# Reordered waits and splits in the attention pass; separate x landing buffer, merged load semaphore and later high/low splits in the wavelet pass

A Trainium2 kernel in raw Bass, reviewed for correctness before it was run.

## The reference

~~~python
import numpy as np
import jax
import jax.numpy as jnp
def _softmax(x, axis=-1):
    return jax.nn.softmax(x, axis=axis)
def _gelu(x):
    return jax.nn.gelu(x, approximate=True)
def _silu(x):
    return jax.nn.silu(x)
def _sigmoid(x):
    return jax.nn.sigmoid(x)
def _layernorm(x, axis=-1, eps=1e-5):
    m = jnp.mean(x, axis=axis, keepdims=True)
    v = jnp.var(x, axis=axis, keepdims=True)
    return (x - m) / jnp.sqrt(v + eps)
def _scatter_add(tgt, idx, src, axis=0):
    return tgt.at[idx].add(src)
def _segment_sum(src, seg, n):
    return jax.ops.segment_sum(src, seg, n)
kernel_name = 'mk_conv_preact_d2_conv_nchw96_cb91d3'
def setup_inputs(seed: int = 0):
    np.random.seed(seed)
    _w = jnp.asarray
    def _rec_inputs():
        import jax
        import jax.numpy as jnp
        _gk = jax.random.key(seed)
        x = -4.65e-05 + 0.9999 * jax.random.normal(jax.random.fold_in(_gk, 1), (8, 96, 256, 256), jnp.float32)
        return x
    x = _rec_inputs()
    def _L0_conv_setup():
        import jax, jax.numpy as jnp
        import numpy as np
        WS = 16
        NH = 8
        EPS = 1e-06
        BN_EPS = 1e-05
        def _l2norm(t):
            return t / jnp.linalg.norm(t, axis=-2, keepdims=True)
        key = jax.random.key(seed)
        k1, k2, k3 = jax.random.split(key, 3)
        B, C, H, W = (8, 96, 256, 256)
        x = jax.random.normal(k1, (B, C, H, W), dtype=jnp.float32)
        w_qkv = jax.random.normal(k2, (3 * C, C), dtype=jnp.float32) * (1.0 / np.sqrt(C))
        w_proj = jax.random.normal(k3, (C, C), dtype=jnp.float32) * (1.0 / np.sqrt(C))
        gamma = jnp.ones((C,), dtype=jnp.float32)
        beta = jnp.zeros((C,), dtype=jnp.float32)
        return {'x': x, 'w_qkv': w_qkv, 'w_proj': w_proj, 'gamma': gamma, 'beta': beta}
    _L0_conv_all = _L0_conv_setup()
    _L0_conv_in = {k: v for k, v in _L0_conv_all.items() if k in ('w_qkv', 'w_proj', 'gamma', 'beta', )}
    del _L0_conv_all
    def _L1_conv_setup():
        import jax, jax.numpy as jnp
        import numpy as np
        WT_LEVELS = 3
        def haar2d(x):
            a = x[:, :, 0::2, 0::2]
            b = x[:, :, 0::2, 1::2]
            c = x[:, :, 1::2, 0::2]
            d = x[:, :, 1::2, 1::2]
            ll = (a + b + c + d) * 0.5
            lh = (a - b + c - d) * 0.5
            hl = (a + b - c - d) * 0.5
            hh = (a - b - c + d) * 0.5
            return jnp.stack([ll, lh, hl, hh], axis=2)
        def ihaar2d(co):
            ll, lh, hl, hh = (co[:, :, 0], co[:, :, 1], co[:, :, 2], co[:, :, 3])
            a = (ll + lh + hl + hh) * 0.5
            b = (ll - lh + hl - hh) * 0.5
            c = (ll + lh - hl - hh) * 0.5
            d = (ll - lh - hl + hh) * 0.5
            B, C, h, w = ll.shape
            top = jnp.stack([a, b], axis=-1).reshape(B, C, h, 2 * w)
            bot = jnp.stack([c, d], axis=-1).reshape(B, C, h, 2 * w)
            return jnp.stack([top, bot], axis=3).reshape(B, C, 2 * h, 2 * w)
        def dwconv(x, w):
            return jax.lax.conv_general_dilated(x, w, (1, 1), 'SAME', dimension_numbers=('NCHW', 'OIHW', 'NCHW'), feature_group_count=x.shape[1])
        key = jax.random.key(seed)
        ks = jax.random.split(key, 5)
        B, C, H, W, K, L = (8, 96, 224, 224, 5, WT_LEVELS)
        x = jax.random.normal(ks[0], (B, C, H, W), jnp.float32)
        base_w = jax.random.normal(ks[1], (C, 1, K, K), jnp.float32) * 0.1
        base_b = jax.random.normal(ks[2], (C,), jnp.float32) * 0.01
        base_scale = jnp.ones((1, C, 1, 1), jnp.float32)
        wconv_w = jax.random.normal(ks[3], (L, 4 * C, 1, K, K), jnp.float32) * 0.1
        wscale = jnp.full((L, 1, 4 * C, 1, 1), 0.1, jnp.float32)
        return {'x': x, 'base_w': base_w, 'base_b': base_b, 'base_scale': base_scale, 'wconv_w': wconv_w, 'wscale': wscale}
    _L1_conv_all = _L1_conv_setup()
    _L1_conv_in = {k: v for k, v in _L1_conv_all.items() if k in ('base_w', 'base_b', 'base_scale', 'wconv_w', 'wscale', )}
    del _L1_conv_all
    return {
        "x": x,
        "L0_conv_w_qkv": _L0_conv_in["w_qkv"],
        "L0_conv_w_proj": _L0_conv_in["w_proj"],
        "L0_conv_gamma": _L0_conv_in["gamma"],
        "L0_conv_beta": _L0_conv_in["beta"],
        "L1_conv_base_w": _L1_conv_in["base_w"],
        "L1_conv_base_b": _L1_conv_in["base_b"],
        "L1_conv_base_scale": _L1_conv_in["base_scale"],
        "L1_conv_wconv_w": _L1_conv_in["wconv_w"],
        "L1_conv_wscale": _L1_conv_in["wscale"],
    }
def reference(x, L0_conv_w_qkv, L0_conv_w_proj, L0_conv_gamma, L0_conv_beta, L1_conv_base_w, L1_conv_base_b, L1_conv_base_scale, L1_conv_wconv_w, L1_conv_wscale):
    import jax
    import jax.numpy as jnp
    def _L0_conv_ref(x, w_qkv, w_proj, gamma, beta):
        import jax, jax.numpy as jnp
        import numpy as np
        WS = 16
        NH = 8
        EPS = 1e-06
        BN_EPS = 1e-05
        def _l2norm(t):
            return t / jnp.linalg.norm(t, axis=-2, keepdims=True)
        B, C, H, W = x.shape
        ws, nh = (WS, NH)
        d = C // nh
        Hp = (H + ws - 1) // ws * ws
        Wp = (W + ws - 1) // ws * ws
        if (Hp, Wp) != (H, W):
            x = jnp.pad(x, ((0, 0), (0, 0), (0, Hp - H), (0, Wp - W)))
        hh, ww = (Hp // ws, Wp // ws)
        qkv = jnp.einsum('oc,bchw->bohw', w_qkv, x)
        qkv = qkv.reshape(B, 3, nh, d, hh, ws, ww, ws)
        qkv = qkv.transpose(1, 0, 4, 6, 2, 3, 5, 7).reshape(3, B * hh * ww, nh, d, ws * ws)
        q, k, v = (qkv[0], qkv[1], qkv[2])
        q = _l2norm(q).transpose(0, 1, 3, 2)
        k = _l2norm(k)
        ksum = k.sum(axis=-1) + EPS
        tailor = 1.0 / (ws * ws + jnp.einsum('bhnc,bhc->bhn', q, ksum))
        kv = jnp.einsum('bhmn,bhcn->bhmc', k, v)
        attn = jnp.einsum('bhnm,bhmc->bhcn', q, kv)
        attn = attn + v.sum(axis=-1, keepdims=True)
        attn = attn * tailor[:, :, None, :]
        out = attn.reshape(B, hh, ww, nh, d, ws, ws)
        out = out.transpose(0, 3, 4, 1, 5, 2, 6).reshape(B, C, Hp, Wp)
        out = out[:, :, :H, :W]
        y = jnp.einsum('oc,bchw->bohw', w_proj, out)
        mean = y.mean(axis=(0, 2, 3), keepdims=True)
        var = y.var(axis=(0, 2, 3), keepdims=True)
        y = (y - mean) * jax.lax.rsqrt(var + BN_EPS)
        y = y * gamma[None, :, None, None] + beta[None, :, None, None]
        return y
    def _L1_conv_ref(x, base_w, base_b, base_scale, wconv_w, wscale):
        import jax, jax.numpy as jnp
        import numpy as np
        WT_LEVELS = 3
        def haar2d(x):
            a = x[:, :, 0::2, 0::2]
            b = x[:, :, 0::2, 1::2]
            c = x[:, :, 1::2, 0::2]
            d = x[:, :, 1::2, 1::2]
            ll = (a + b + c + d) * 0.5
            lh = (a - b + c - d) * 0.5
            hl = (a + b - c - d) * 0.5
            hh = (a - b - c + d) * 0.5
            return jnp.stack([ll, lh, hl, hh], axis=2)
        def ihaar2d(co):
            ll, lh, hl, hh = (co[:, :, 0], co[:, :, 1], co[:, :, 2], co[:, :, 3])
            a = (ll + lh + hl + hh) * 0.5
            b = (ll - lh + hl - hh) * 0.5
            c = (ll + lh - hl - hh) * 0.5
            d = (ll - lh - hl + hh) * 0.5
            B, C, h, w = ll.shape
            top = jnp.stack([a, b], axis=-1).reshape(B, C, h, 2 * w)
            bot = jnp.stack([c, d], axis=-1).reshape(B, C, h, 2 * w)
            return jnp.stack([top, bot], axis=3).reshape(B, C, 2 * h, 2 * w)
        def dwconv(x, w):
            return jax.lax.conv_general_dilated(x, w, (1, 1), 'SAME', dimension_numbers=('NCHW', 'OIHW', 'NCHW'), feature_group_count=x.shape[1])
        B, C, H, W = x.shape
        cur = x
        level_coeffs = []
        for i in range(WT_LEVELS):
            co = haar2d(cur)
            cur = co[:, :, 0]
            h, w = co.shape[-2:]
            flat = co.reshape(B, C * 4, h, w)
            flat = dwconv(flat, wconv_w[i]) * wscale[i]
            level_coeffs.append(flat.reshape(B, C, 4, h, w))
        next_ll = jnp.zeros_like(level_coeffs[-1][:, :, 0])
        for i in reversed(range(WT_LEVELS)):
            co = level_coeffs[i].at[:, :, 0].add(next_ll)
            next_ll = ihaar2d(co)
        base = dwconv(x, base_w) * base_scale + base_b.reshape(1, C, 1, 1)
        return base + next_ll
    def _gn(v, G=32, eps=1e-5):
        B_, C_, H_, W_ = v.shape
        g = v.reshape(B_, G, C_ // G, H_, W_)
        m = jnp.mean(g, axis=(2, 3, 4), keepdims=True)
        s = jnp.var(g, axis=(2, 3, 4), keepdims=True)
        return ((g - m) / jnp.sqrt(s + eps)).reshape(v.shape)
    def _ln_c(v, eps=1e-6):
        m = jnp.mean(v, axis=1, keepdims=True)
        s = jnp.var(v, axis=1, keepdims=True)
        return (v - m) / jnp.sqrt(s + eps)
    def _ln_t(v, eps=1e-5):
        m = jnp.mean(v, axis=-1, keepdims=True)
        s = jnp.var(v, axis=-1, keepdims=True)
        return (v - m) / jnp.sqrt(s + eps)
    def _to_tokens(v):
        B_, C_, H_, W_ = v.shape
        return v.reshape(B_, C_, H_ * W_).transpose(0, 2, 1)
    def _from_tokens(t, like):
        B_, C_, H_, W_ = like.shape
        return t.transpose(0, 2, 1).reshape(B_, C_, H_, W_)
    x = x + _L0_conv_ref(_gn(x), L0_conv_w_qkv, L0_conv_w_proj, L0_conv_gamma, L0_conv_beta)
    x = x + _L1_conv_ref(_gn(x), L1_conv_base_w, L1_conv_base_b, L1_conv_base_scale, L1_conv_wconv_w, L1_conv_wscale)
    return x
_drawn_inputs = setup_inputs
def setup_inputs(seed=0):
    import zlib
    import numpy as np
    out = dict(_drawn_inputs(seed))
    spreads = {'L0_conv_gamma': (1.0, 0.2),
     'L0_conv_beta': (0.0, 0.1),
     'L1_conv_base_scale': (1.0, 0.2),
     'L1_conv_wscale': (0.10000000149011612, 0.6)}
    factors = {'L1_conv_base_b': 8.0}
    for name, (base, spread) in spreads.items():
        noise = np.random.default_rng([zlib.crc32(name.encode()), seed]).standard_normal(out[name].shape)
        drawn = base * np.exp(spread * noise) if base else spread * noise
        out[name] = jnp.asarray(drawn.astype(out[name].dtype))
    for name, factor in factors.items():
        out[name] = (out[name] * factor).astype(out[name].dtype)
    return out
~~~

## The kernel before

This version passed the check below.

Parts that the change does not touch are left out, as marked.

~~~python
from contextlib import ExitStack
import concourse.bass as bass
from concourse import mybir
F32 = mybir.dt.float32
F32R = mybir.dt.float32r
ALU = mybir.AluOpType
ACT = mybir.ActivationFunctionType
AX = mybir.AxisListType
B, C, H, W = 8, 96, 256, 256
WS, NH = 16, 8
HD = C // NH
GROUPS = 32
ROWS_STRIP = WS
STRIPS_IMG = H // ROWS_STRIP
STRIPS = B * STRIPS_IMG
STRIP = ROWS_STRIP * W
PAIRS = W // WS // 2
WIN = WS * WS
TOK = 2 * WIN
TG = TOK // 128
LAST = STRIPS * PAIRS
STAT = 6
GN_EPS, BN_EPS, K_EPS = 1e-5, 1e-5, 1e-6
TAPS = 5
HALF = W // 2
WROWS = 64
HALO = 4
OROWS = 52
WINDOWS = -(-H // OROWS)
PAIRW = -(-WINDOWS // 2)
IMGS = 4
SETS = B // IMGS
ZW = HALF + 4
# ... lines 34 to 37 left out
NPAR = 2 + 2 * B
# ... lines 39 to 42 left out
def wt_attention_kernel(nc, x, wqkv_t, wp_t, gamma, beta, base_w, base_b, base_scale, wconv, wscale,
                        ident, gmean, head96, head8, keps, down, up, inside, out):
    y_dram = nc.dram_tensor("y_scratch", [B, C, H, W], F32, kind="Internal").ap()
    vec1 = nc.dram_tensor("vec1", [C, NV1 * V1], F32, kind="Internal").ap()
    vec2 = nc.dram_tensor("vec2", [C, NV2 * V2], F32, kind="Internal").ap()
    vec3 = nc.dram_tensor("vec3", [C, NV2 * V2], F32, kind="Internal").ap()
    par_dram = nc.dram_tensor("params", [C, NPAR], F32, kind="Internal").ap()
    x_strips = x.rearrange("b c (s r) w -> b s c (r w)", r=ROWS_STRIP)
    y_strips = y_dram.rearrange("b c (s r) w -> b s c (r w)", r=ROWS_STRIP)
    with ExitStack() as ctx:
        def sb(name, shape):
            return ctx.enter_context(nc.sbuf_tensor(name, shape, F32))
        def sem(name):
            return ctx.enter_context(nc.semaphore(name))
# ... lines 57 to 65 left out
        with ExitStack() as ph:
            xs = ph.enter_context(nc.sbuf_tensor("xs0", [C, 2, STRIP], F32))
            stat_x = ph.enter_context(nc.sbuf_tensor("stat_x", [C, B, 128 * STAT], F32))
            pads = ph.enter_context(nc.sbuf_tensor("pads", [C, NV1 * V1 + 2 * NV2 * V2], F32))
# ... lines 70 to 72 left out
            def ps_(name, shape):
                return ph.enter_context(nc.psum_tensor(name, shape, F32))
            def sem_(name):
                return ph.enter_context(nc.semaphore(name))
            def sb_(name, shape):
                return ph.enter_context(nc.sbuf_tensor(name, shape, F32))
# ... lines 79 to 194 left out
            def _(dve):
# ... lines 196 to 225 left out
                dve.wait_ge(gvars, 1)
                v.tensor_scalar(tot[:], ps_v[:, 0:B], GN_EPS, None, ALU.add).then_inc(veps, 1)
                dve.wait_ge(sd, 1)
                link(v.reciprocal(r0[:], dev[:]))
                link(v.scalar_tensor_tensor(out=nb0[:], in0=gm0[:], scalar=-1.0, in1=r0[:], op0=ALU.mult, op1=ALU.mult))
        until_params = ctx.enter_context(ExitStack())
        stat_y = until_params.enter_context(nc.sbuf_tensor("stat_y", [C, LAST * STAT], F32))
        with ExitStack() as ph:
            xs = ph.enter_context(nc.sbuf_tensor("xs1", [C, 2, STRIP], F32))
            ys = ph.enter_context(nc.sbuf_tensor("ys", [C, 2, STRIP], F32))
            def ps_(name, shape):
                return ph.enter_context(nc.psum_tensor(name, shape, F32))
            def sem_(name):
                return ph.enter_context(nc.semaphore(name))
            def sb_(name, shape):
                return ph.enter_context(nc.sbuf_tensor(name, shape, F32))
            QR = C + NH
            wqkv_sb = sb_("wqkv_sb", [C, 3 * C])
            wqkv_hi, wqkv_lo = (ph.enter_context(nc.sbuf_tensor(n, [C, 3 * C], F32R)) for n in ("wqkv_hi", "wqkv_lo"))
            xn_hi, xn_lo = (ph.enter_context(nc.sbuf_tensor(n, [C, 2, TOK], F32R)) for n in ("xn_hi", "xn_lo"))
# ... lines 246 to 272 left out
            GW = C + 1
# ... lines 274 to 282 left out
            q_ready, kv_ready = sem_("q_ready"), sem_("kv_ready")
            q_copied, qsq_ready, ksq_ready, v_copied = (sem_(n) for n in ("q_copied", "qsq_ready", "ksq_ready", "v_copied"))
            kss_ready, kn_ready, krec_ready, khat_ready = (sem_(n) for n in ("kss_ready", "kn_ready", "krec_ready", "khat_ready"))
            qss_ready, qn_ready = sem_("qss_ready"), sem_("qn_ready")
            g_ready, gm_ready = sem_("g_ready"), sem_("gm_ready")
            den_ready, rden_ready, rdenx_ready = sem_("den_ready"), sem_("rden_ready"), sem_("rdenx_ready")
            num_ready, rb_copied, att_ready = sem_("num_ready"), sem_("rb_copied"), sem_("att_ready")
            y_ready, y_copied, y_counted, xy_counted = (sem_(n) for n in ("y_ready", "y_copied", "y_counted", "xy_counted"))
            xy_summed = sem_("xy_summed")
            y_placed, pool_turn, pe_turn = sem_("y_placed"), sem_("pool_turn"), sem_("pe_turn")
            block = ph.enter_context(nc.Block())
            @block.sync
            def _(sp):
                for dst, src in ((wqkv_sb, wqkv_t), (wp_sb, wp_t), (head96_sb, head96), (head8_sb, head8),
                                 (keps_sb, keps)):
                    sp.dma_start(dst[:], src).then_inc(w_in, 16)
                def load(n, k):
                    b, s = (n // STRIPS_IMG, n % STRIPS_IMG)
                    sp.dma_start(xs[:, k, :], x_strips[bass.ds(b, 1), bass.ds(s, 1)].squeeze()).then_inc(x_in[k], 16)
                def store(n, k):
                    b, s = (n // STRIPS_IMG, n % STRIPS_IMG)
                    sp.dma_start(y_strips[bass.ds(b, 1), bass.ds(s, 1)].squeeze(), ys[:, k, :]).then_inc(y_stored[k], 16)
                for k in range(2):
                    load(k, k)
                with sp.Fori(0, STRIPS // 2 - 1) as m:
                    for k in range(2):
                        sp.wait_ge(xn_ready, (m * 2 + k + 1) * PAIRS)
                        load(m * 2 + (k + 2), k)
                        sp.wait_ge(y_placed, (m * 2 + k + 1) * PAIRS)
                        store(m * 2 + k, k)
                for n in (STRIPS - 2, STRIPS - 1):
                    sp.wait_ge(y_placed, (n + 1) * PAIRS)
                    store(n, n % 2)
                for k in range(2):
                    sp.wait_ge(y_stored[k], 16 * STRIPS // 2)
            @block.scalar
            def _(act):
# ... lines 320 to 327 left out
                def copy_y(n, j, first=False):
                    u = n * PAIRS + j
                    if not first:
                        act.wait_ge(xy_counted, u - 1)
                        act.wait_ge(y_placed, u - 1)
                    act.wait_ge(y_ready, u + 1)
                    s_.activation(yt[:, j % 2, :], ps_y[:], ACT.Copy).then_inc(y_copied, 1)
                def back(n, k, j, d):
                    return (n, k, j - d) if j >= d else (n - 1, 1 - k, j - d + PAIRS)
                def step(n, k, j, first=False, last=False, load_no=None):
# ... lines 338 to 343 left out
                    s_.activation(knorm[:, 1, :], knorm[:, 0, :], ACT.Sqrt).then_inc(kn_ready, 1)
                    if not (first and j < 2):
                        nn, _, jj = back(n, k, j, 2)
                        copy_y(nn, jj, first and j < 4)
                    if not (first and j < 1):
                        copy_den(u - 1)
                    act.wait_ge(q_ready, u + 1)
                    s_.activation(q_sb[0:C, j % 2, :], ps_q[:], ACT.Copy).then_inc(q_copied, 1)
                    s_.activation(qsq[:], ps_q[:], ACT.Square).then_inc(qsq_ready, 1)
                    if not (first and j < 1):
                        spread(u - 1)
                    if j + 2 == PAIRS and not last:
                        act.wait_ge(x_in[1 - k], load_no)
                    if not (first and j < 2):
                        act.wait_ge(xy_counted, u - 1)
                    act.wait_ge(qss_ready, u + 1)
                    s_.activation(q_sb[C:QR, j % 2, :], ps_qn[C:QR, :], ACT.Sqrt).then_inc(qn_ready, 1)
                    if not (first and j < 1):
                        copy_rb(u - 1)
                    if j + 2 < PAIRS:
                        normalise(n, k, j + 2)
                    elif not last:
                        normalise(n + 1, 1 - k, j + 2 - PAIRS)
                def copy_den(u):
                    act.wait_ge(num_ready, u + 1)
                    s_.activation(den_sb[C:QR, :], ps_num[C:QR, :], ACT.Copy).then_inc(den_copied, 1)
                def spread(u):
                    act.wait_ge(rden_ready, u + 1)
                    s_.activation(rden_x[:].rearrange("p g (h c) -> p (g h) c", h=NH),
# ... lines 373 to 399 left out
            def _(pool):
                nc.gpsimd.memset(khat[:, :, C:QR], 1.0).then_inc(ones_set, 1)
                nc.gpsimd.memset(v_sb[:, :, C:C + 1], 1.0).then_inc(ones_set, 1)
                def leading(u, j, first=False):
                    pool.wait_ge(xn_ready, u + 1)
                    if not first:
# ... lines 406 to 408 left out
                def place(n, k, j, stored_no=None):
# ... lines 410 to 414 left out
                    nc.gpsimd.tensor_copy(dst, yt[:, j % 2, :].rearrange("p (g r c) -> p g r c", g=2, r=WS)
                                          ).then_inc(y_placed, 1)
                def strips(m, first=False, last=False):
                    for k in range(2):
# ... lines 419 to 516 left out
            def _(dve):
# ... lines 518 to 521 left out
                def unit_k(u):
# ... lines 523 to 528 left out
                    v.tensor_tensor(khat[:, :, 0:C].rearrange("p g (h c) -> p g h c", c=HD),
                                    ps_kv[:, :, 0:C].rearrange("p g (h c) -> p g h c", c=HD),
                                    knorm[:, 2, :].rearrange("p (g h) -> p g h", g=TG).unsqueeze(3).to_broadcast(
                                        [128, TG, NH, HD]), ALU.mult).then_inc(khat_ready, 1)
                def attend(u):
                    dve.wait_ge(rb_copied, u + 1)
                    v.tensor_tensor(att[:], ps_num[0:C, :], rb_sb[:], ALU.mult).then_inc(att_ready, 1)
                def window_sums(u):
                    dve.wait_ge(g_ready, u + 1)
                    g = ps_g[0:QR, 0:2 * GW].rearrange("p (w c) -> p w c", w=2)
                    v.tensor_tensor(kv_sb[:, :, 0:C], g[:, :, 0:C], head96_sb[:].unsqueeze(1).to_broadcast([QR, 2, C]), ALU.mult)
                    for w in range(2):
                        last = v.scalar_tensor_tensor(out=kv_sb[:, w, C:QR], in0=g[:, w, C:C + 1].to_broadcast([QR, NH]),
                                                      scalar=keps_sb[:], in1=head8_sb[:], op0=ALU.add, op1=ALU.mult)
                    last.then_inc(gm_ready, 1)
                def count_y(u, j):
                    dve.wait_ge(y_copied, u + 1)
                    v.bn_stats(stat_y[:, bass.ds(u * STAT, STAT)], yt[:, j % 2, :]).then_inc(y_counted, 1)
                def count_xy(u, j):
                    v.tensor_tensor_reduce(out=junk[:], in0=yt[:, j % 2, :], in1=xn[:, j % 4, :], scale=1.0, scalar=0.0,
                                           op0=ALU.mult, op1=ALU.add, accum_out=cxy8[:, 0, j:j + 1]
                                           ).then_inc(xy_counted, 1)
                def sum_strip(n):
                    dve.wait_ge(xy_counted, (n + 1) * PAIRS)
                    v.tensor_reduce(cxy_strip[:, bass.ds(n, 1)], cxy8[:, 0, :], AX.X, ALU.add).then_inc(xy_summed, 1)
                def trailing(u, j):
                    dve.wait_ge(xhi_ready, u + 1)
                    v.tensor_tensor(xn_lo[:, j % 2, :], xn[:, j % 4, :], xn_hi[:, j % 2, :].bitcast(F32), ALU.subtract
                                    ).then_inc(xlo_ready, 1)
                def step(u, j, n, first=False, last=False):
                    unit_k(u)
                    if not (last and j == PAIRS - 1):
                        trailing(u + 1, j + 1)
                    if not (first and j < 2):
                        count_y(u - 2, (j - 2) % PAIRS)
                    if not (first and j < 1):
                        invert_den(u - 1)
                    window_sums(u)
                    if not (first and j < 2):
                        count_xy(u - 2, (j - 2) % PAIRS)
                        if j == 1:
                            sum_strip(n - 1)
                            dve.wait_ge(xy_summed, n)
                    if not (first and j < 1):
                        attend(u - 1)
                dve.wait_ge(w_in, 80)
                dve.wait_ge(w_hi, 1)
                v.tensor_tensor(wqkv_lo[:], wqkv_sb[:], wqkv_hi[:].bitcast(F32), ALU.subtract).then_inc(w_split, 1)
                trailing(0, 0)
                for j in range(PAIRS):
                    step(j, j, 0, first=True)
# ... lines 580 to 593 left out
        with ExitStack() as ph:
            def sb_(name, shape):
                return ph.enter_context(nc.sbuf_tensor(name, shape, F32))
            def sem_(name):
                return ph.enter_context(nc.semaphore(name))
# ... lines 599 to 603 left out
            ps_m = ph.enter_context(nc.psum_tensor("ps_m2", [C, 512], F32))
            ps_v = ph.enter_context(nc.psum_tensor("ps_v2", [C, 512], F32))
# ... lines 606 to 626 left out
            def _(dve):
# ... lines 628 to 680 left out
                link(v.reciprocal(r1[:], tmp[:]))
                link(v.tensor_scalar(tmp[:], m1[:], s1[:, 5:6], -1.0, ALU.subtract, ALU.mult))
                tt(par[:, 2 + B:2 + 2 * B], tmp[:], r1[:], ALU.mult)
                link(v.tensor_copy(par[:, 2:2 + B], r1[:]))
                link(v.tensor_copy(par[:, 0:1], s1[:, 4:5]))
                tt(par[:, 1:2], s1[:, 5:6], gb[:, 2:3], ALU.add)
                dve.sem_inc(par_set, 1)
        until_params.close()
        with ExitStack() as ph:
            def ps_(name, shape):
                return ph.enter_context(nc.psum_tensor(name, shape, F32))
            def sem_(name):
                return ph.enter_context(nc.semaphore(name))
            def sb_(name, shape):
                return ph.enter_context(nc.sbuf_tensor(name, shape, F32))
            def sbr_(name, shape):
                return ph.enter_context(nc.sbuf_tensor(name, shape, F32R))
            LO, HI = 1, 0
            x1 = [sb_(f"x1_{g}", [128, PAIRW, IMGS, W]) for g in range(SETS)]
            yb = sb_("yb", [128, PAIRW, IMGS, W])
            ob = sb_("ob", [128, PAIRW, IMGS, W])
            z = sb_("z", [128, WINDOWS, IMGS, HALF])
            zb = [[sbr_(f"zb{g}_{h}", [128, WINDOWS, IMGS, ZW]) for h in range(2)] for g in range(SETS)]
            raw1 = sb_("raw1", [128, 2 * TAPS, WROWS])
            raw2 = sb_("raw2", [128, 2 * TAPS, HALF])
            raw3 = sb_("raw3", [128, 2 * TAPS, HALF])
            mat1 = [[sbr_(f"mat1_{k}_{h}", [128, TAPS, 2 * WROWS]) for h in range(2)] for k in range(2)]
            mat2 = [[sbr_(f"mat2_{k}_{h}", [128, 2, TAPS, HALF]) for h in range(2)] for k in range(2)]
            mat3 = [[sbr_(f"mat3_{k}_{h}", [128, 2, TAPS, HALF]) for h in range(2)] for k in range(2)]
            prm = [sb_(f"prm_{k}", [128, NPAR]) for k in range(2)]
            shift = [sb_(f"shift_{k}", [128, PAIRW, B]) for k in range(2)]
            down_sb = sbr_("down_sb", [128, WINDOWS, HALF])
            up_sb = sbr_("up_sb", [128, WINDOWS, 2 * WROWS])
            inside_sb = sb_("inside_sb", [128, PAIRW])
            ll1 = sb_("ll1", [128, IMGS, HALF])
            in2 = sb_("in2", [128, 2, IMGS, HALF // 2])
            in3 = sb_("in3", [128, 2, IMGS, HALF // 4])
            in2_p = [sbr_(f"in2_{h}", [128, 2, IMGS, HALF // 2 + 4]) for h in range(2)]
            in3_p = [sbr_(f"in3_{h}", [128, 2, IMGS, HALF // 4 + 4]) for h in range(2)]
            next_p = [sbr_(f"next_{h}", [128, IMGS * HALF]) for h in range(2)]
            s3 = sb_("s3", [128, IMGS * HALF // 4])
            up3 = sb_("up3", [128, IMGS * HALF // 4, 2])
            low2 = sb_("low2", [128, IMGS * HALF // 2])
            next_ll = sb_("next_ll", [128, IMGS * HALF // 2, 2])
            ps_w = [ps_(f"ps_w{t}", [128, IMGS * HALF]) for t in range(WINDOWS)]
            ps_ll = ps_("ps_ll", [128, IMGS * HALF])
            ps_2 = ps_("ps_2", [128, 2, IMGS * HALF // 2])
            ps_3 = ps_("ps_3", [128, 2, 256])
            prm_in = [sem_(f"prm_in{k}") for k in range(2)]
            pool_turn, sp_turn = sem_("pool_turn_c"), sem_("sp_turn")
            raw_in, mats_hi, mats_ready = sem_("raw_in"), sem_("mats_hi"), sem_("mats_ready")
            const_in, zeroed = sem_("constc_in"), sem_("zeroed")
            xg_in = [sem_(f"xg_in{g}") for g in range(SETS)]
            y_in, down_set = sem_("y_in"), sem_("down_set")
            z_hi, z_lo, in2_hi, in2_lo, in3_hi, in3_lo, next_hi, next_lo = (
                sem_(n) for n in ("z_hi", "z_lo", "in2_hi", "in2_lo", "in3_hi", "in3_lo", "next_hi", "next_lo"))
            x1_ready, shift_ready, z_act, z_dve = (sem_(n) for n in ("x1_ready", "shift_ready", "z_act", "z_dve"))
            ll_ready, ll_copied, in2_ready, in3_ready = (sem_(n) for n in ("ll_ready", "ll_copied", "in2_ready", "in3_ready"))
            l3_ready, s3_copied, up3_ready, l2_ready, low2_ready, next_ready = (
                sem_(n) for n in ("l3_ready", "s3_copied", "up3_ready", "l2_ready", "low2_ready", "next_ready"))
            win_ready = sem_("win_ready")
            out_ready = sem_("out_ready")
            LEAD = 3 * WINDOWS
            stored = sem_("stored")
            block = ph.enter_context(nc.Block())
            NLOAD = WINDOWS * 16
            NRAW = (4 + 2 + 4) * 16
            def zero_pads(eng):
                for t_ in (*x1, yb, *zb[0], *zb[1], *in2_p, *in3_p):
                    eng.memset(t_[:].bitcast(F32), 0.0).then_inc(zeroed, 1)
            N_ZERO = SETS + 1 + 2 * SETS + 4
            down_raw = z[:, 0:2].rearrange("p t b w -> p (t b w)")[:, 0:WINDOWS * HALF].rearrange(
                "p (t w) -> p t w", t=WINDOWS)
            up_raw = z[:, 2:4].rearrange("p t b w -> p (t b w)")[:, 0:WINDOWS * HALF].rearrange(
                "p (t w) -> p t w", t=WINDOWS)
            @block.sync
            def _(sp):
                for dst, src in ((down_raw, down), (up_raw, up), (inside_sb[:], inside)):
                    sp.dma_start(dst, src).then_inc(const_in, 16)
                def load_prm(c, k):
                    sp.dma_start(prm[k][:], bass.AP(tensor=par_dram.tensor, offset=c * NPAR, ap=[[0, 128], [1, NPAR]])
                                 ).then_inc(prm_in[k], 16)
                def load_raw(c):
                    for ia in range(2):
                        for q in range(2):
                            first = q * WROWS + ia
                            sp.dma_start(raw1[first:first + WROWS - 1:2, :, :],
                                         bass.AP(tensor=vec1.tensor,
                                                 offset=c * (NV1 * V1) + ((2 * ia + q) * 2 * TAPS * V1 + 2),
                                                 ap=[[2, WROWS // 2], [V1, 2 * TAPS], [1, WROWS]])).then_inc(raw_in, 16)
                    for ia in range(2):
                        sp.dma_start(raw2[ia:128:2, :, :],
                                     bass.AP(tensor=vec2.tensor, offset=c * (NV2 * V2) + (ia * 2 * TAPS * V2 + 2),
                                             ap=[[2, HALF // 2], [V2, 2 * TAPS], [1, HALF]])).then_inc(raw_in, 16)
                    for rho in range(4):
                        sp.dma_start(raw3[rho:128:4, :, :],
                                     bass.AP(tensor=vec3.tensor,
                                             offset=c * (NV2 * V2) + (rho // 2 * 2 * TAPS * V2 + 4),
                                             ap=[[4, HALF // 4], [V2, 2 * TAPS], [1, HALF]])).then_inc(raw_in, 16)
                def load(dst, src, c, g, landed):
                    for t in range(WINDOWS):
                        lo, hi, skip = window_rows(t)
                        p = (t % 2) * WROWS + skip
                        sp.dma_start(dst[p:p + hi - lo, t // 2],
                                     src[IMGS * g:IMGS * (g + 1), bass.ds(c, 1), lo:hi, :].rearrange(
                                         "b o h w -> (o h) b w")).then_inc(landed, 16)
                def store(c, g, count):
                    for t in range(WINDOWS):
                        sp.wait_ge(out_ready, count * WINDOWS + (LEAD + t + 1))
                        sp.sem_inc(sp_turn, 1)
                        n = min(OROWS, H - OROWS * t)
                        p = (t % 2) * WROWS + HALO
                        sp.dma_start(out[IMGS * g:IMGS * (g + 1), bass.ds(c, 1), OROWS * t:OROWS * t + n, :].rearrange(
                            "b o h w -> (o h) b w"), ob[p:p + n, t // 2]).then_inc(stored, 16)
                def group(m, k, g, last=False):
                    c = m * 2 + k
                    if not (last and k == 1):
                        sp.wait_ge(x1_ready, m * (4 * PAIRW) + (2 * k + g + 2) * PAIRW)
                        sp.sem_inc(sp_turn, 1)
                        load(yb, y_dram, c + 1, g, y_in)
                    store(c, g, m * 4 + (2 * k + g))
                    if not (last and k == 1):
                        load(x1[g], x, m * 2 + (k + 1), g, xg_in[g])
                sp.wait_ge(zeroed, N_ZERO)
                load_raw(0)
                sp.sem_inc(stored, 16)
                for k in range(2):
                    load_prm(k, k)
                load(yb, y_dram, 0, 0, y_in)
                for g in range(SETS):
                    load(x1[g], x, 0, g, xg_in[g])
                sp.wait_ge(x1_ready, PAIRW)
                load(yb, y_dram, 0, 1, y_in)
                sp.wait_ge(mats_ready, 1)
                load_raw(1)
                with sp.Fori(0, C // 2 - 1) as m:
                    for k in range(2):
                        for g in range(SETS):
                            group(m, k, g)
                            if g == 0:
                                sp.wait_ge(mats_ready, m * 2 + (k + 2))
                                load_raw(m * 2 + (k + 2))
                        load_prm(m * 2 + (k + 2), k)
                for k in range(2):
                    for g in range(SETS):
                        group(C // 2 - 1, k, g, last=True)
                sp.wait_ge(stored, 16 * WINDOWS * C * SETS + 16)
            @block.gpsimd
            def _(pool):
# ... lines 830 to 855 left out
            DVE_T = range(3)
            ACT_T = range(3, WINDOWS)
            N_ACT = WINDOWS + len(ACT_T)
# ... lines 859 to 867 left out
            def _(act):
                def norm(o, i, scale, bias):
                    return nc.scalar.activation(o, i, ACT.Identity, scale=scale, bias=bias)
                def even(m, k, g, ts):
                    act.wait_ge(shift_ready, m * 2 + k + 1)
                    for t in ts:
                        act.wait_ge(x1_ready, m * (4 * PAIRW) + (2 * k + g) * PAIRW + t // 2 + 1)
                        z_ops(norm, k, g, t, 0).then_inc(z_act, 1)
                def odd(k, g):
                    for t in ACT_T:
                        z_ops(norm, k, g, t, 1).then_inc(z_act, 1)
                def leading(qn, g, ts):
                    for t in ts:
                        if t in DVE_T:
                            act.wait_ge(z_dve, qn * len(DVE_T) + t + 1)
                            act.wait_ge(z_act, qn * N_ACT + t + 1)
                        else:
                            act.wait_ge(z_act, qn * N_ACT + (WINDOWS + t - len(DVE_T) + 1))
                        nc.scalar.activation(zb[g][HI][:, t, :, 2:2 + HALF], z[:, t], ACT.Copy).then_inc(z_hi, 1)
                def steps(m, k, g, last):
                    qn = m * 4 + (2 * k + g)
                    m2, k2, g2 = next_group(m, k, g)
                    act.wait_ge(ll_ready, qn + 1)
                    nc.scalar.activation(ll1[:].rearrange("p b w -> p (b w)"), ps_ll[:], ACT.Copy).then_inc(ll_copied, 1)
                    act.wait_ge(in2_ready, qn * 2 + 2)
                    nc.scalar.activation(in2_p[HI][:, :, :, 2:2 + HALF // 2], in2[:], ACT.Copy).then_inc(in2_hi, 1)
                    act.wait_ge(in3_ready, qn + 1)
                    nc.scalar.activation(in3_p[HI][:, :, :, 2:2 + HALF // 4], in3[:], ACT.Copy).then_inc(in3_hi, 1)
                    if not last:
                        even(m2, k2, g2, DVE_T)
                    act.wait_ge(l3_ready, qn + 1)
                    nc.scalar.activation(s3[:], ps_3[:, 0, 0:IMGS * HALF // 4], ACT.Copy).then_inc(s3_copied, 1)
                    if not last:
                        even(m2, k2, g2, ACT_T)
                        odd(k2, g2)
                        leading(qn + 1, g2, DVE_T)
                    act.wait_ge(next_ready, qn + 1)
                    nc.scalar.activation(next_p[HI][:], next_ll[:].rearrange("p n c -> p (n c)"), ACT.Copy
                                         ).then_inc(next_hi, 1)
                    if not last:
                        leading(qn + 1, g2, ACT_T)
                even(0, 0, 0, range(WINDOWS))
                odd(0, 0)
                leading(0, 0, range(WINDOWS))
                pair = groups(steps)
                with act.Fori(0, C // 2 - 1) as m:
                    pair(m)
                pair(C // 2 - 1, True)
            @block.tensor
            def _(pe):
# ... lines 918 to 922 left out
                def steps(m, k, g, last_group):
                    qn = m * 4 + (2 * k + g)
                    pe.wait_ge(z_lo, qn * WINDOWS + WINDOWS)
                    for t in range(WINDOWS):
                        for h in (HI, LO):
                            last = mm(ps_ll[:], down_sb[:, t, :], zb[g][h][:, t, :, 2:2 + HALF], start=t + h == 0,
                                      stop=t + h == WINDOWS)
                    last.then_inc(ll_ready, 1)
                    pe.wait_ge(mats_ready, m * 2 + k + 1)
                    def conv(t):
                        pe.wait_ge(out_ready, qn * WINDOWS + (LEAD + t + 1 - WINDOWS))
                        for d in range(TAPS):
                            split(ps_w[t][:], [mat1[k][h][:, d, :] for h in range(2)],
                                  [zb[g][h][:, t, :, d:d + HALF] for h in range(2)], d == 0, False)
                    def level(ps, mat, src, n):
                        for s in range(2):
                            for d in range(TAPS):
# ... lines 940 to 944 left out
                    pe.wait_ge(in3_lo, qn + 1)
                    level(ps_3, mat3, in3_p, HALF // 4).then_inc(l3_ready, 1)
                    pe.wait_ge(in2_lo, qn + 1)
                    level(ps_2, mat2, in2_p, HALF // 2).then_inc(l2_ready, 1)
                    for t in range(3, WINDOWS):
                        conv(t)
                    pe.wait_ge(next_lo, qn + 1)
                    for t in range(WINDOWS):
                        for h in (HI, LO):
                            last = mm(ps_w[t][:], up_sb[:, t, :], next_p[h][:], start=False, stop=h == LO)
                        last.then_inc(win_ready, 1)
                pe.wait_ge(down_set, 2)
                pe.wait_ge(zeroed, N_ZERO)
                pair = groups(steps)
                with pe.Fori(0, C // 2) as m:
                    pair(m)
            @block.vector
            def _(dve):
                v = nc.vector
                def norm(o, i, scale, bias):
                    return v.tensor_scalar(o, i, scale, bias, ALU.mult, ALU.add)
                def make_x1(m, k, g):
                    qn = m * 4 + (2 * k + g)
                    if g == 0:
                        dve.wait_ge(prm_in[k], m * 16 + 16)
                        v.tensor_tensor(shift[k][:], prm[k][:, 2 + B:2 + 2 * B].unsqueeze(1).to_broadcast([128, PAIRW, B]),
                                        inside_sb[:].unsqueeze(2).to_broadcast([128, PAIRW, B]), ALU.mult
                                        ).then_inc(shift_ready, 1)
                    dve.wait_ge(xg_in[g], m * (2 * NLOAD) + (k + 1) * NLOAD)
                    dve.wait_ge(y_in, qn * NLOAD + NLOAD)
                    for i in range(PAIRW):
                        n = 128 if 2 * i + 1 < WINDOWS else WROWS
                        v.scalar_tensor_tensor(out=x1[g][0:n, i].rearrange("p b w -> p (b w)"),
                                               in0=yb[0:n, i].rearrange("p b w -> p (b w)"), scalar=prm[k][0:n, 0:1],
                                               in1=x1[g][0:n, i].rearrange("p b w -> p (b w)"), op0=ALU.mult, op1=ALU.add
                                               ).then_inc(x1_ready, 1)
                def odd(m, k, g):
                    dve.wait_ge(shift_ready, m * 2 + k + 1)
                    dve.wait_ge(x1_ready, m * (4 * PAIRW) + (2 * k + g + 1) * PAIRW)
                    for t in DVE_T:
                        z_ops(norm, k, g, t, 1).then_inc(z_dve, 1)
                def trailing(qn, g, ts):
                    for t in ts:
                        dve.wait_ge(z_hi, qn * WINDOWS + t + 1)
                        v.tensor_tensor(zb[g][LO][:, t, :, 2:2 + HALF], z[:, t],
                                        zb[g][HI][:, t, :, 2:2 + HALF].bitcast(F32), ALU.subtract).then_inc(z_lo, 1)
                def down_levels(qn):
                    dve.wait_ge(ll_copied, qn + 1)
                    for s, op in enumerate((ALU.add, ALU.subtract)):
                        v.tensor_tensor(in2[:, s], ll1[:, :, 0::2], ll1[:, :, 1::2], op).then_inc(in2_ready, 1)
                    dve.wait_ge(in2_ready, qn * 2 + 2)
                    for s, op in enumerate((ALU.add, ALU.subtract)):
                        last = v.tensor_tensor(in3[:, s], in2[:, 0, :, 0::2], in2[:, 0, :, 1::2], op)
                    last.then_inc(in3_ready, 1)
                    for hi, lo, full, part, n in ((in3_hi, in3_lo, in3, in3_p, HALF // 4),
                                                  (in2_hi, in2_lo, in2, in2_p, HALF // 2)):
                        dve.wait_ge(hi, qn + 1)
                        v.tensor_tensor(part[LO][:, :, :, 2:2 + n], full[:], part[HI][:, :, :, 2:2 + n].bitcast(F32),
                                        ALU.subtract).then_inc(lo, 1)
                def up_levels(qn):
                    n = IMGS * HALF // 4
# ... lines 1006 to 1019 left out
                def finish(qn, k, g):
                    for t in range(WINDOWS):
# ... lines 1022 to 1025 left out
                        for q in range(2):
                            last = v.scalar_tensor_tensor(
                                out=ob[p:p + WROWS, t // 2].rearrange("p b w -> p (b w)")[:, q::2],
                                in0=ps_w[t][q * WROWS:(q + 1) * WROWS, :], scalar=prm[k][p:p + WROWS, 1:2],
                                in1=x1[g][p:p + WROWS, t // 2].rearrange("p b w -> p (b w)")[:, q::2],
                                op0=ALU.add, op1=ALU.add)
                        last.then_inc(out_ready, 1)
                def steps(m, k, g, last):
                    qn = m * 4 + (2 * k + g)
                    m2, k2, g2 = next_group(m, k, g)
                    down_levels(qn)
                    if not last:
                        make_x1(m2, k2, g2)
                        odd(m2, k2, g2)
                    up_levels(qn)
                    if not last:
                        trailing(qn + 1, g2, DVE_T)
                    next_trailing(qn)
                    if not last:
                        trailing(qn + 1, g2, ACT_T)
                    finish(qn, k, g)
                dve.wait_ge(const_in, 48)
                v.tensor_copy(down_sb[:], down_raw).then_inc(down_set, 1)
                v.tensor_copy(up_sb[:], up_raw).then_inc(down_set, 1)
                dve.wait_ge(zeroed, N_ZERO)
                dve.sem_inc(out_ready, LEAD)
                make_x1(0, 0, 0)
                odd(0, 0, 0)
                trailing(0, 0, range(WINDOWS))
                pair = groups(steps)
                with dve.Fori(0, C // 2 - 1) as m:
                    pair(m)
                pair(C // 2 - 1, True)
def kernel(**inputs):
# ... lines 1060 to 1099 left out
    args = [nc.dram_tensor(f"in_{k}", v.shape, mybir.dt.from_np(v.dtype), kind="ExternalInput").ap()
            for k, v in feeds.items()]
    out = nc.dram_tensor("out_0", (B, C, H, W), F32, kind="ExternalOutput").ap()
# ... lines 1103 to 1106 left out
~~~

## The change

In the attention pass the change takes work off the critical chain. VectorE inverts the denominator before it makes the next unit's low part, and ScalarE waits for the x·y sum only just before it overwrites that `xn` slot. In the wavelet pass, x now lands in its own buffer `xb` beside `yb`, so both operands of a group are prefetched together two groups ahead under one semaphore, and `make_x1` writes `x1[g]` from them. The high/low splits of the next group move behind the split of `next_ll`, so TensorE receives `next_p` sooner.

~~~diff
--- before.py
+++ after.py
@@ -288,9 +288,9 @@
             den_ready, rden_ready, rdenx_ready = sem_("den_ready"), sem_("rden_ready"), sem_("rdenx_ready")
             num_ready, rb_copied, att_ready = sem_("num_ready"), sem_("rb_copied"), sem_("att_ready")
             y_ready, y_copied, y_counted, xy_counted = (sem_(n) for n in ("y_ready", "y_copied", "y_counted", "xy_counted"))
             xy_summed = sem_("xy_summed")
-            y_placed, pool_turn, pe_turn = sem_("y_placed"), sem_("pool_turn"), sem_("pe_turn")
+            y_placed, pool_turn, pe_turn, act_turn = (sem_(n) for n in ("y_placed", "pool_turn", "pe_turn", "act_turn"))
             block = ph.enter_context(nc.Block())
             @block.sync
             def _(sp):
                 for dst, src in ((wqkv_sb, wqkv_t), (wp_sb, wp_t), (head96_sb, head96), (head8_sb, head8),
@@ -353,14 +353,15 @@
                     if not (first and j < 1):
                         spread(u - 1)
                     if j + 2 == PAIRS and not last:
                         act.wait_ge(x_in[1 - k], load_no)
-                    if not (first and j < 2):
-                        act.wait_ge(xy_counted, u - 1)
                     act.wait_ge(qss_ready, u + 1)
                     s_.activation(q_sb[C:QR, j % 2, :], ps_qn[C:QR, :], ACT.Sqrt).then_inc(qn_ready, 1)
                     if not (first and j < 1):
                         copy_rb(u - 1)
+                    if not (first and j < 2):
+                        act.wait_ge(xy_counted, u - 1)
+                        act.sem_inc(act_turn, 1)
                     if j + 2 < PAIRS:
                         normalise(n, k, j + 2)
                     elif not last:
                         normalise(n + 1, 1 - k, j + 2 - PAIRS)
@@ -556,14 +557,14 @@
                     v.tensor_tensor(xn_lo[:, j % 2, :], xn[:, j % 4, :], xn_hi[:, j % 2, :].bitcast(F32), ALU.subtract
                                     ).then_inc(xlo_ready, 1)
                 def step(u, j, n, first=False, last=False):
                     unit_k(u)
-                    if not (last and j == PAIRS - 1):
-                        trailing(u + 1, j + 1)
                     if not (first and j < 2):
                         count_y(u - 2, (j - 2) % PAIRS)
                     if not (first and j < 1):
                         invert_den(u - 1)
+                    if not (last and j == PAIRS - 1):
+                        trailing(u + 1, j + 1)
                     window_sums(u)
                     if not (first and j < 2):
                         count_xy(u - 2, (j - 2) % PAIRS)
                         if j == 1:
@@ -696,8 +697,9 @@
             def sbr_(name, shape):
                 return ph.enter_context(nc.sbuf_tensor(name, shape, F32R))
             LO, HI = 1, 0
             x1 = [sb_(f"x1_{g}", [128, PAIRW, IMGS, W]) for g in range(SETS)]
+            xb = sb_("xb", [128, PAIRW, IMGS, W])
             yb = sb_("yb", [128, PAIRW, IMGS, W])
             ob = sb_("ob", [128, PAIRW, IMGS, W])
             z = sb_("z", [128, WINDOWS, IMGS, HALF])
             zb = [[sbr_(f"zb{g}_{h}", [128, WINDOWS, IMGS, ZW]) for h in range(2)] for g in range(SETS)]
@@ -729,10 +731,9 @@
             prm_in = [sem_(f"prm_in{k}") for k in range(2)]
             pool_turn, sp_turn = sem_("pool_turn_c"), sem_("sp_turn")
             raw_in, mats_hi, mats_ready = sem_("raw_in"), sem_("mats_hi"), sem_("mats_ready")
             const_in, zeroed = sem_("constc_in"), sem_("zeroed")
-            xg_in = [sem_(f"xg_in{g}") for g in range(SETS)]
-            y_in, down_set = sem_("y_in"), sem_("down_set")
+            xy_in, down_set = sem_("xy_in"), sem_("down_set")
             z_hi, z_lo, in2_hi, in2_lo, in3_hi, in3_lo, next_hi, next_lo = (
                 sem_(n) for n in ("z_hi", "z_lo", "in2_hi", "in2_lo", "in3_hi", "in3_lo", "next_hi", "next_lo"))
             x1_ready, shift_ready, z_act, z_dve = (sem_(n) for n in ("x1_ready", "shift_ready", "z_act", "z_dve"))
             ll_ready, ll_copied, in2_ready, in3_ready = (sem_(n) for n in ("ll_ready", "ll_copied", "in2_ready", "in3_ready"))
@@ -742,14 +743,14 @@
             out_ready = sem_("out_ready")
             LEAD = 3 * WINDOWS
             stored = sem_("stored")
             block = ph.enter_context(nc.Block())
-            NLOAD = WINDOWS * 16
+            NLOAD = 2 * WINDOWS * 16
             NRAW = (4 + 2 + 4) * 16
             def zero_pads(eng):
-                for t_ in (*x1, yb, *zb[0], *zb[1], *in2_p, *in3_p):
+                for t_ in (xb, yb, *zb[0], *zb[1], *in2_p, *in3_p):
                     eng.memset(t_[:].bitcast(F32), 0.0).then_inc(zeroed, 1)
-            N_ZERO = SETS + 1 + 2 * SETS + 4
+            N_ZERO = 2 + 2 * SETS + 4
             down_raw = z[:, 0:2].rearrange("p t b w -> p (t b w)")[:, 0:WINDOWS * HALF].rearrange(
                 "p (t w) -> p t w", t=WINDOWS)
             up_raw = z[:, 2:4].rearrange("p t b w -> p (t b w)")[:, 0:WINDOWS * HALF].rearrange(
                 "p (t w) -> p t w", t=WINDOWS)
@@ -776,15 +777,16 @@
                         sp.dma_start(raw3[rho:128:4, :, :],
                                      bass.AP(tensor=vec3.tensor,
                                              offset=c * (NV2 * V2) + (rho // 2 * 2 * TAPS * V2 + 4),
                                              ap=[[4, HALF // 4], [V2, 2 * TAPS], [1, HALF]])).then_inc(raw_in, 16)
-                def load(dst, src, c, g, landed):
+                def load(c, g):
                     for t in range(WINDOWS):
                         lo, hi, skip = window_rows(t)
                         p = (t % 2) * WROWS + skip
-                        sp.dma_start(dst[p:p + hi - lo, t // 2],
-                                     src[IMGS * g:IMGS * (g + 1), bass.ds(c, 1), lo:hi, :].rearrange(
-                                         "b o h w -> (o h) b w")).then_inc(landed, 16)
+                        for dst, src in ((xb, x), (yb, y_dram)):
+                            sp.dma_start(dst[p:p + hi - lo, t // 2],
+                                         src[IMGS * g:IMGS * (g + 1), bass.ds(c, 1), lo:hi, :].rearrange(
+                                             "b o h w -> (o h) b w")).then_inc(xy_in, 16)
                 def store(c, g, count):
                     for t in range(WINDOWS):
                         sp.wait_ge(out_ready, count * WINDOWS + (LEAD + t + 1))
                         sp.sem_inc(sp_turn, 1)
@@ -796,22 +798,18 @@
                     c = m * 2 + k
                     if not (last and k == 1):
                         sp.wait_ge(x1_ready, m * (4 * PAIRW) + (2 * k + g + 2) * PAIRW)
                         sp.sem_inc(sp_turn, 1)
-                        load(yb, y_dram, c + 1, g, y_in)
+                        load(c + 1, g)
                     store(c, g, m * 4 + (2 * k + g))
-                    if not (last and k == 1):
-                        load(x1[g], x, m * 2 + (k + 1), g, xg_in[g])
                 sp.wait_ge(zeroed, N_ZERO)
                 load_raw(0)
                 sp.sem_inc(stored, 16)
                 for k in range(2):
                     load_prm(k, k)
-                load(yb, y_dram, 0, 0, y_in)
-                for g in range(SETS):
-                    load(x1[g], x, 0, g, xg_in[g])
+                load(0, 0)
                 sp.wait_ge(x1_ready, PAIRW)
-                load(yb, y_dram, 0, 1, y_in)
+                load(0, 1)
                 sp.wait_ge(mats_ready, 1)
                 load_raw(1)
                 with sp.Fori(0, C // 2 - 1) as m:
                     for k in range(2):
@@ -899,14 +897,13 @@
                     nc.scalar.activation(s3[:], ps_3[:, 0, 0:IMGS * HALF // 4], ACT.Copy).then_inc(s3_copied, 1)
                     if not last:
                         even(m2, k2, g2, ACT_T)
                         odd(k2, g2)
-                        leading(qn + 1, g2, DVE_T)
                     act.wait_ge(next_ready, qn + 1)
                     nc.scalar.activation(next_p[HI][:], next_ll[:].rearrange("p n c -> p (n c)"), ACT.Copy
                                          ).then_inc(next_hi, 1)
                     if not last:
-                        leading(qn + 1, g2, ACT_T)
+                        leading(qn + 1, g2, range(WINDOWS))
                 even(0, 0, 0, range(WINDOWS))
                 odd(0, 0)
                 leading(0, 0, range(WINDOWS))
                 pair = groups(steps)
@@ -969,15 +966,14 @@
                         dve.wait_ge(prm_in[k], m * 16 + 16)
                         v.tensor_tensor(shift[k][:], prm[k][:, 2 + B:2 + 2 * B].unsqueeze(1).to_broadcast([128, PAIRW, B]),
                                         inside_sb[:].unsqueeze(2).to_broadcast([128, PAIRW, B]), ALU.mult
                                         ).then_inc(shift_ready, 1)
-                    dve.wait_ge(xg_in[g], m * (2 * NLOAD) + (k + 1) * NLOAD)
-                    dve.wait_ge(y_in, qn * NLOAD + NLOAD)
+                    dve.wait_ge(xy_in, qn * NLOAD + NLOAD)
                     for i in range(PAIRW):
                         n = 128 if 2 * i + 1 < WINDOWS else WROWS
                         v.scalar_tensor_tensor(out=x1[g][0:n, i].rearrange("p b w -> p (b w)"),
                                                in0=yb[0:n, i].rearrange("p b w -> p (b w)"), scalar=prm[k][0:n, 0:1],
-                                               in1=x1[g][0:n, i].rearrange("p b w -> p (b w)"), op0=ALU.mult, op1=ALU.add
+                                               in1=xb[0:n, i].rearrange("p b w -> p (b w)"), op0=ALU.mult, op1=ALU.add
                                                ).then_inc(x1_ready, 1)
                 def odd(m, k, g):
                     dve.wait_ge(shift_ready, m * 2 + k + 1)
                     dve.wait_ge(x1_ready, m * (4 * PAIRW) + (2 * k + g + 1) * PAIRW)
@@ -1037,13 +1033,11 @@
                     if not last:
                         make_x1(m2, k2, g2)
                         odd(m2, k2, g2)
                     up_levels(qn)
-                    if not last:
-                        trailing(qn + 1, g2, DVE_T)
                     next_trailing(qn)
                     if not last:
-                        trailing(qn + 1, g2, ACT_T)
+                        trailing(qn + 1, g2, range(WINDOWS))
                     finish(qn, k, g)
                 dve.wait_ge(const_in, 48)
                 v.tensor_copy(down_sb[:], down_raw).then_inc(down_set, 1)
                 v.tensor_copy(up_sb[:], up_raw).then_inc(down_set, 1)
~~~

## The check

The check is the build for the chip, then a run in the instruction-level simulator with its race detector on. The run must end, and the outputs must be finite and agree with the reference within bounds. The ways it can end:

A. it passes
B. a data race: two accesses to the same memory (SBUF, PSUM or DRAM) that nothing orders, a PSUM bank conflict among them
C. a semaphore race: a wait that different increments can meet, or an increment or clear that is not ordered with a wait and can change what the wait sees
D. deadlock or hang: instructions wait on each other for ever, whether the build finds the cycle, the simulator stops, or the run times out
E. NaN or inf turns up in an output or on the way
F. wrong values: finite, but they differ from the reference by more than the check allows
G. a read of memory that was never written or still holds another tile's data, or an access out of bounds
H. the build refuses the kernel: no space, an operand or instruction that the hardware rules do not allow, or a check of the builder such as low-precision accumulation
I. the chip stops the program with an error

## The review, before the run

**xb and yb, DMA against VectorE.** Load 0 is issued at the start and load 1 after `sp.wait_ge(x1_ready, PAIRW)`. `group` qn issues load qn+2 after `x1_ready >= (qn+2)*PAIRW`, which means `make_x1(qn+1)` has finished reading both buffers. `make_x1(qn)` waits `xy_in >= qn*NLOAD + NLOAD`. One load is 5 windows × 2 DMAs × 16 = 160, which equals the new `NLOAD`. Load qn+1 cannot start before that wait has passed, so no later increment can meet it. Loads 0 to 191 are all issued, since the last two groups skip theirs. The final count is 30720, against about 15400 on the largest counters before.

**x1[g], no longer a DMA target.** `make_x1(qn+1)` overwrites what group qn-1 used.
- ScalarE's reads for qn-1 reach VectorE through `z_act`, then `leading`, then the `z_hi` waits in `trailing(qn-1)`.
- VectorE's own reads in `finish(qn-1)` come earlier in its queue, and `dve.wait_ge(in2_ready, qn * 2 + 2)` lies between those reads and the new write.

**Uninitialised data.** `x1` is no longer zeroed, but `make_x1` writes 128 partitions for pairs 0 and 1 and 64 for pair 2. Window 4 sits at partitions 0–63 of pair 2, so the unwritten half should not be read; `z_ops` is not shown, but `finish` reads by `p:p+WROWS`. Rows outside the image stay zero because `xb` and `yb` are zeroed whole and no DMA writes them. The zeroed tensors are 2+4+4 = 10 and `N_ZERO` is 2+4+4 = 10.

**Moved splits in the wavelet pass.** ScalarE now runs `next_hi` and then `leading` over five windows; VectorE runs `next_trailing` and then `trailing` over five. The orders match. `z_hi` and `z_lo` still rise by five per group in window order, and `z_act` still by seven. TensorE needs `z_lo(qn+1)` only in its next group, so no cycle forms. `zb[g2]` was last read by TensorE in qn-1, which the `l3_ready` and `l2_ready` waits cover.

**Space.** The wavelet pass per partition:
- `x1`, `xb`, `yb`, `ob`: 61440 B
- `z`: 10240; `zb`: 42240
- raw: 12800; mats: 51200
- the rest: about 26 KB

The total is about 203.9 KB. The Trainium skill's SBUF page gives about 208 KiB usable, 212992 B. That leaves about 9 KB for the outer tensors in lines 57–65, which look like small per-channel vectors.

**Attention pass, ScalarE.** The `xy_counted >= u-1` wait protects `xn[(j+2)%4]`, and it still precedes `normalise(u+2)`. `copy_rb(u-1)` now runs before it, and the old position also happened to order `attend(u-2)`'s read of `rb_sb`. That order survives. `copy_y(u-2)` in the same step waits `y_ready >= u-1`, and TensorE makes that y from `att(u-2)`. Moving a wait later cannot add a cycle. `act_turn` is only incremented.

`copy_rb` and the q-norm Sqrt can now overlap `window_sums(u)`, which reads `ps_g`. A bank conflict would need `ps_g` to share a bank with those tensors. The likely layout (kv 2, q, qn, num, g, rb, y) fills eight banks without sharing.

**Attention pass, VectorE.** `trailing(u+1)` now follows `count_y(u-2)` and `invert_den(u-1)`. This would deadlock if TensorE put the projections of u+1 before y(u-2) or num(u-1). `ps_kv` looks single-buffered, so kv(u+1) must follow `khat_ready(u)`. y(u-2) and num(u-1) naturally fill TensorE while the k norm of u is computed. The `xn_lo` overwrite moves later, which is only safer.

**Least trust.** The moved `trailing` deserves the least trust because TensorE's order is not shown. The SBUF total comes next.

**Numerics.** The arithmetic and its operands are unchanged.

Chances: A 81%, B 5%, C 2%, D 5%, E 1%, F 1%, G 1%, H 3%, I 1%.

Forecast: A

## The result

The version passed the check.

## Why

The run ended, the values agreed with the reference, and no race was reported. The lines shown explain most of that.

**xb and yb.** They are single buffers shared by all groups. VectorE reads load qn after `dve.wait_ge(xy_in, qn * NLOAD + NLOAD)`. One load is 5 windows × 2 DMAs × 16 = 160, and `NLOAD = 2 * WINDOWS * 16` is 160.

- SP issues load qn+2 only after `sp.wait_ge(x1_ready, m * (4 * PAIRW) + (2 * k + g + 2) * PAIRW)`, which is (qn+2) × 3. By then `make_x1(qn+1)` has read both buffers.
- Load 1 follows `sp.wait_ge(x1_ready, PAIRW)`. So only one load is in flight, and no later increment can fill an earlier count. The Trainium skill's DMA page warns of that when in-flight DMAs share a semaphore.
- Had `NLOAD` stayed at 80, group 0's wait could have passed with half of the 160 counted, while `make_x1` read bytes still being written.

**Zeroing.** The list is now `xb, yb`, four `zb` tensors and four padded inputs, which makes 10. `N_ZERO = 2 + 2 * SETS + 4` is 10. The old expression gives 11, so leaving it would have stopped SP, TensorE and VectorE at `wait_ge(zeroed, N_ZERO)` for ever.

Rows outside the image rely on `xb` and `yb` staying zero there. `x1` needs no memset, because `make_x1` writes every partition that a window covers.

**x1[g].** `make_x1(qn+1)` replaces what group qn-1 used. ScalarE's reads were before its `z_hi` increments, and VectorE waited for all five of those in `trailing` for that group. The reads in `finish(qn-1)` come earlier in VectorE's own order, with further waits in between.

**Moved splits in the wavelet pass.** ScalarE performs `next_hi` and then `leading` over five windows; VectorE performs `next_trailing` and then `trailing` over five. `z_hi` and `z_lo` still rise in window order. On VectorE, `trailing(qn+1)` stands after `up_levels(qn)`, so the split of group qn+1 is not needed to produce `next_ready` for group qn.

**xn in the attention pass.** `act.wait_ge(xy_counted, u - 1)` still comes before `normalise` of unit u+2, which overwrites the slot that `count_xy(u-2)` read. Without it, no wait on the lines shown would have kept ScalarE from writing `xn[:, j % 4, :]` under VectorE's read. Moving it below the `qn_ready` Sqrt and `copy_rb` removes a condition from those two and leaves `normalise` with the same ones. The order of `copy_rb`'s write of `rb_sb` after the read in `attend(u-2)` now rests on other waits, such as `copy_y`'s wait on `y_ready` earlier in the step.

**Later trailing(u+1).** VectorE now needs y(u-2) and the denominator of u-1 before it makes the low part for u+1. That works only if TensorE does not ask for that low part before producing those two. TensorE's order is in the lines left out. The completed run shows that no endless wait arises, but not by which lines.

**Space.** The listed wavelet tensors total 203,868 B per partition. The build accepted the kernel, so the tensors held open from earlier fit as well.

The evidence does not settle the layout of the attention pass's PSUM banks, the body of `z_ops`, or what `act_turn` is for; no line shown waits on it. Whether the change is faster is not run.

## On a chip

The Trainium skill's PSUM page says that two engines on one bank and quadrant at once raise an error and can return wrong data; `copy_rb` and the q-norm Sqrt may now overlap VectorE's PSUM reads in new ways, and, with the bank layout not printed, the simulator's race detector is the evidence shown that they do not conflict. No chip run is shown, so timing and the accuracy of ScalarE's Sqrt there are open.

## The review in hindsight

The forecast was right. The deciding step was the count for the merged load: 160 per load against `NLOAD`, together with "Load qn+1 cannot start before that wait has passed". That closed the shared-semaphore risk, which is the largest new one in the wavelet pass. The zeroing count of 10 against 10 and the ordering of `x1[g]` closed the next two.

The attention half is thinner. "The likely layout (kv 2, q, qn, num, g, rb, y) fills eight banks" and "naturally fill TensorE" are guesses about lines left out, and the review did name the moved `trailing` as the place deserving least trust.

"Moving a wait later cannot add a cycle" is right: `normalise` keeps the same waits before it and the two operations in between lose one. It says nothing of races, which the review argued separately for `xn` and `rb_sb`. Moving work that signals another engine, such as `leading` or `trailing`, does add conditions and needs its own trace; the review gave that trace only briefly.

## What to carry to other kernels

When two load streams are merged under one semaphore, recount the increments per load and check that the next load is issued only after a signal from the last reader. When a buffer joins or leaves a list of zeroed tensors, recount the total that the waiting engines name. When a wait moves later, list the accesses it protected, those it ordered by accident included, and check that it or another wait still stands before each; when a signalling operation moves later, trace what its new predecessors need.
